# Residual graph convolutions, gated graph recurrence, and pooled node-group MLP

A Trainium2 kernel in raw Bass, and a series of changes to it. Each change is traced through the code, then its result is given.

The kernel runs three phases, each a software pipeline in which every engine executes its own list of steps. Phase A (`run_a`, `step_a`) takes four graphs per step through two graph layers with residual adds and normalisation and leaves the result in `x2`. Phase B (`run_b`, `half_b`) runs `L` gated recurrent graph updates on two alternating sets of four graphs, with TensorE filling PSUM banks, ScalarE applying the gates, and VectorE and Pool doing elementwise work. Phase C (`run_c`, `step_c`) pools eight graphs per step into node groups and applies a two-layer MLP per group. Beyond the order of each engine's own queue, order between instructions comes from counted semaphores: `then_inc` on the producer and `wait_ge` on the consumer, with `a_x2` and `b_x3` as the gates between phases. ScalarE fills `maskT`, which is `[P, B]`, from `P` columns of `bank[5]`, so `B` is 128 and `STEPS_A` is 32.

## The inputs

The reference program's inputs, by name, type and shape:

~~~text
x: float32 [128, 128, 128]
adj: float32 [128, 128, 128]
nodemask: float32 [128, 128]
L0_gnn_W: float32 [128, 128]
L0_gnn_bias: float32 [128]
L0_gnn_prelu_a: float32 []
L1_gnn_weight: float32 [128, 128]
L1_gnn_bias: float32 [128]
L2_gnn_weight: float32 [5, 128, 128]
L2_gnn_w_ih: float32 [384, 128]
L2_gnn_w_hh: float32 [384, 128]
L2_gnn_b_ih: float32 [384]
L2_gnn_b_hh: float32 [384]
L3_gnn_W1: float32 [5, 128, 256]
L3_gnn_b1: float32 [5, 256]
L3_gnn_W2: float32 [5, 256, 128]
L3_gnn_b2: float32 [5, 128]
L3_gnn_fusion_w: float32 [5]
~~~

## The kernel

This version passes the check below. Parts that the changes do not touch are left out, as marked.

~~~python
from contextlib import ExitStack
import concourse.bass as bass
from concourse import mybir
ALU = mybir.AluOpType
ACT = mybir.ActivationFunctionType
F32 = mybir.dt.float32
F32R = mybir.dt.float32r
F16 = mybir.dt.float16
AX_X = mybir.AxisListType.X
P = 128
EPS = 1e-5
RUNS = [[(0, 25)], [(0, 9)], [(0, 1), (9, 6)], [(6, 3), (12, 3)], [(3, 3), (9, 3)]]
SIZES = [sum(n for _, n in runs) for runs in RUNS]
OFFS = [sum(SIZES[:g]) for g in range(len(SIZES))]
SLOTS = sum(SIZES)
NODES = SIZES[0]
NG = len(RUNS)
SQ = [n * n for n in SIZES]
SQ_OFFS = [sum(SQ[:g]) for g in range(NG)]
def graph_stack_kernel(nc, x, adj, nodemask, w0, bias0, prelu_a, w1, bias1, gw, w_ih, w_hh,
                       b_ih, b_hh, l3_w1, l3_b1, l3_w2, l3_b2, fusion_w, out):
    B, N, D = x.shape
    L = gw.shape[0]
    G4 = 4
    STEPS_A = B // G4
    ITERS = B // (2 * G4)
    G8 = 8
    STEPS_C = B // G8
    GATE = 3 * D
    HC = l3_w1.shape[2] // P
    SL8 = G8 * SLOTS
    SMALL = 6 + NG + NG * HC
    assert N == P and D == P
    an_dram = nc.dram_tensor("an_dram", (B, sum(SQ)), F32, kind="Internal").ap()
# ... lines 35 to 38 left out
    with ctx:
        def sem(name):
            return ctx.enter_context(nc.semaphore(name))
        def sb(name, shape, dt=F32, scope=ctx):
            return scope.enter_context(nc.sbuf_tensor(name, shape, dt))
        x2 = sb("x2", [P, B * D])
        ident = sb("ident", [P, P])
        w0_sb = sb("w0_sb", [P, D])
        w1_sb = sb("w1_sb", [P, D])
        bias0_bc = sb("bias0_bc", [P, D])
        bias1_bc = sb("bias1_bc", [P, D])
        alpha = sb("alpha", [P, 1])
        smallT = sb("smallT", [P, SMALL])
        bih, bhh = smallT[:, 0:3], smallT[:, 3:6]
        b2T, b1T = smallT[:, 6:6 + NG], smallT[:, 6 + NG:SMALL]
        brz = sb("brz", [P, 2])
        maskT = sb("maskT", [P, B])
        half = sb("half", [P, G8])
        eps = sb("eps", [P, G8])
        wx_hi = sb("wx_hi", [P, L * GATE], F32R)
        wx_lo = sb("wx_lo", [P, L * GATE], F32R)
        wh_hi = sb("wh_hi", [P, GATE], F32R)
        wh_lo = sb("wh_lo", [P, GATE], F32R)
        v1 = sb("v1", [P, NG * HC * P])
        v2 = sb("v2", [P, NG * HC * P])
        nw = sb("nw", [P, NG])
        nwb2 = sb("nwb2", [P, NG])
        anT = sb("anT", [P, sum(SQ)])
        bank = [ctx.enter_context(nc.psum_tensor(f"bank{i}", [P, 512], F32)) for i in range(6)]
        bank67 = ctx.enter_context(nc.psum_tensor("bank67", [P, 1024], F32))
# ... lines 69 to 83 left out
        ADJ = [sb(f"adj{i}", [P, G4 * N], scope=sa) for i in range(4)]
        X0 = [sb(f"x0_{i}", [P, G4 * D], scope=sa) for i in range(4)]
        ADJT = [sb(f"adjT{i}", [P, G4 * N], scope=sa) for i in range(4)]
# ... lines 87 to 89 left out
        U = sb("u", [P, G4 * D], scope=sa)
        V = sb("v", [P, G4 * D], scope=sa)
# ... lines 92 to 104 left out
        ADJR = [sb(f"adjr{s}", [P, G4 * N], scope=sbb) for s in range(2)]
        A16 = [sb(f"a16_{s}", [P, G4 * N], F16, scope=sbb) for s in range(2)]
        X2S = [sb(f"x2s{s}", [P, G4 * D], scope=sbb) for s in range(2)]
        HT = [sb(f"ht{s}", [P, G4 * N], scope=sbb) for s in range(2)]
        HT_HI = [sb(f"hth{s}", [P, G4 * N], F32R, scope=sbb) for s in range(2)]
        HT_LO = [sb(f"htl{s}", [P, G4 * N], F32R, scope=sbb) for s in range(2)]
        PT_HI = [sb(f"pth{s}", [P, G4 * N], F32R, scope=sbb) for s in range(2)]
        PT_LO = [sb(f"ptl{s}", [P, G4 * N], F32R, scope=sbb) for s in range(2)]
        HN_HI = [sb(f"hnh{s}", [P, G4 * D], F16, scope=sbb) for s in range(2)]
        HN_LO = [sb(f"hnl{s}", [P, G4 * D], F16, scope=sbb) for s in range(2)]
        RT = [sb(f"rt{s}", [P, G4 * N], scope=sbb) for s in range(2)]
        ZW = [sb(f"zw{s}", [P, G4 * N], scope=sbb) for s in range(2)]
        ZH = [sb(f"zh{s}", [P, G4 * N], scope=sbb) for s in range(2)]
        WB = [sb(f"wb{s}", [P, G4 * N], scope=sbb) for s in range(2)]
        YB = [sb(f"yb{s}", [P, G4 * D], scope=sbb) for s in range(2)]
        STB = [sb(f"stb{s}", [P, G4 * 6], scope=sbb) for s in range(2)]
        MVB = [sb(f"mvb{s}", [P, G4 * 2], scope=sbb) for s in range(2)]
        VEB = [sb(f"veb{s}", [P, G4], scope=sbb) for s in range(2)]
        RSB = [sb(f"rsb{s}", [P, G4], scope=sbb) for s in range(2)]
        sbb.close()
        X3S = sb("x3s", [P, G8 * D])
        SP_T = sb("sp_t", [P, SL8])
        HID = [sb(f"hid{c}", [P, SL8]) for c in range(HC)]
        TT = sb("tt", [P, SL8])
        TN = sb("tn", [P, G8 // 2 * P])
        OT = sb("ot", [P, SL8])
        YO = sb("yo", [P, 2 * G8 * D])
        STC = sb("stc", [P, G8 * 6])
        MVC = sb("mvc", [P, 2 * G8 * 2])
        VEC = sb("vec", [P, G8])
        RSC = sb("rsc", [P, 2 * G8])
# ... lines 136 to 162 left out
        def sem2(name):
            return [sem(f"{name}{s}") for s in range(2)]
# ... lines 165 to 182 left out
        def steps_a(role):
            last_lag = 4
            total = STEPS_A + last_lag
            def peeled(k):
                role(k, k % 4, lambda lag: 0 <= k - lag < STEPS_A)
            return peeled, total
        def run_a(eng, role):
            peeled, total = steps_a(role)
            for k in range(4):
                peeled(k)
            with eng.Fori(1, STEPS_A // 4) as j:
                for m in range(4):
                    role(j * 4 + m, m, lambda lag: True)
            for k in range(STEPS_A, total):
                peeled(k)
        items = [(s, l) for l in range(L) for s in range(2)]
        def run_b(eng, half_step):
            def body(it, last):
                for j, (s, l) in enumerate(items):
                    if j + 1 < len(items):
                        first = (*items[j + 1], it)
                    else:
                        first = None if last else (*items[0], it + 1)
                    third = None
                    if j == 0:
                        third = "last" if not (isinstance(it, int) and it == 0) else None
                        third = (1, L - 1, it - 1) if third else None
                        if isinstance(it, int) and it == 0:
                            third = None
                    elif items[j - 1][1] == L - 1:
                        third = (*items[j - 1], it)
                    half_step(first, (s, l, it), third)
            half_step((*items[0], 0), None, None)
            body(0, False)
            with eng.Fori(1, ITERS - 1) as it:
                body(it, False)
            body(ITERS - 1, True)
            half_step(None, None, (1, L - 1, ITERS - 1))
        def run_c(eng, step):
            for k in range(4):
                step(k, k % 2, lambda lag: k - lag >= 0)
            with eng.Fori(2, STEPS_C // 2) as j:
                for m in range(2):
                    step(j * 2 + m, m, lambda lag: True)
            for k in range(STEPS_C, STEPS_C + 2):
                step(k, k % 2, lambda lag: k - lag < STEPS_C)
        def wait_apart(eng, signal, value):
            eng.wait_ge(w_ident, 2)
            eng.wait_ge(signal, value)
        def cols(t, i):
            return t[:, i * P:(i + 1) * P]
        def bc4(t):
            return t[:, :].unsqueeze(1).to_broadcast([P, G4, D])
        def v4(t):
            return t.rearrange("p (s d) -> p s d", s=G4)
        @block.sync
        def _(sp):
            sp.dma_start(sc_raw[:, 0:3 * P].rearrange("p (g d) -> p g d", g=3),
# ... lines 241 to 247 left out
            sp.dma_start(small[3:6, :], b_hh.rearrange("(g p) -> g p", p=P)).then_inc(w_ld_tr, 16)
            sp.dma_start(small[6:6 + NG, :], l3_b2).then_inc(w_ld_tr, 16)
            sp.dma_start(small[6 + NG:SMALL, :], l3_b1.rearrange("g (c p) -> (g c) p", p=P)).then_inc(w_ld_tr, 16)
            sp.dma_start(w0_sb[:, :], w0).then_inc(w_ld_misc, 16)
            sp.dma_start(w1_sb[:, :], w1).then_inc(w_ld_misc, 16)
# ... lines 253 to 255 left out
            def load_a(k, m, has):
                if not has(0):
                    return
                if not (isinstance(k, int) and k < 4):
                    sp.wait_ge(a_w0, k - 3)
                sp.dma_start(v4(ADJ[m][:, :]), adj_nm[:, bass.ds(k * G4, G4), :]).then_inc(a_ld[m], 16)
                sp.dma_start(v4(X0[m][:, :]), x_nm[:, bass.ds(k * G4, G4), :]).then_inc(a_ld[m], 16)
            for k in range(4):
                load_a(k, k, lambda lag: True)
# ... lines 265 to 274 left out
            def load_b(s, it):
                if not (isinstance(it, int) and it == 0):
                    sp.wait_ge(b_t0[s], it)
                    sp.wait_ge(b_hnl[s], L * it - (L - 1))
                    sp.wait_ge(b_a16[s], it)
                q = it * 2 + s
                sp.dma_start(X2S[s][:, :], x2[:, bass.ds(q * G4 * D, G4 * D)]).then_inc(b_ldx[s], 16)
                sp.dma_start(v4(ADJR[s][:, :]), adj_nm[:, bass.ds(q * G4, G4), :]).then_inc(b_lda[s], 16)
            sp.wait_ge(w_v, W_AN)
            sp.dma_start(an_dram, anT[:, :]).then_inc(an_st, 16)
            sp.wait_ge(a_x2, STEPS_A)
            for s in range(2):
                load_b(s, 0)
# ... lines 288 to 321 left out
            for i in range(2):
                sp.wait_ge(c_out[i], 16 * (STEPS_C // 2))
        @block.gpsimd
        def _(pool):
            nc.gpsimd.memset(ident[:, :], 0.0).then_inc(w_ident, 1)
            pool.wait_ge(w_ident, 1)
            nc.gpsimd.affine_select(out=ident[:, :], in_=ident[:, :], compare_op=ALU.not_equal, fill=1.0,
                                    base=0, pattern=[[-1, P]], channel_multiplier=1).then_inc(w_ident, 1)
            nc.gpsimd.memset(half[:, :], -0.5).then_inc(w_consts, 1)
            nc.gpsimd.memset(half53[:, :], -0.5).then_inc(w_consts, 1)
            nc.gpsimd.memset(eps[:, :], EPS).then_inc(w_consts, 1)
            pool.wait_ge(w_consts, 3)
            pool.wait_ge(w_v, W_DEG)
            nc.gpsimd.tensor_tensor(dinv[:, :], deg[:, :], half53[:, :], ALU.pow).then_inc(w_pow, 1)
            def rstd(mv, ve, rs, n, s_mv, at, s_ve, s_rs):
                pool.wait_ge(s_mv, at)
                nc.gpsimd.tensor_tensor(ve[:, :], mv.rearrange("p (s t) -> p s t", t=2)[:, :, 1],
                                        eps[:, 0:n], ALU.add).then_inc(s_ve, 1)
                pool.wait_ge(s_ve, at)
                nc.gpsimd.tensor_tensor(rs, ve[:, :], half[:, 0:n], ALU.pow).then_inc(s_rs, 1)
            def step_a(k, m, has):
                if has(2):
                    pool.wait_ge(a_x1, k - 1)
                    nc.gpsimd.tensor_tensor(v4(X1B[m % 2][:, :]), v4(X1[(m - 2) % 4][:, :]),
                                            bc4(bias1_bc), ALU.add).then_inc(a_x1b, 1)
                if has(1):
                    rstd(MV0[(m - 1) % 2][:, :], VE0, RS0[(m - 1) % 2][:, :], G4, a_mv0, k, a_ve0, a_rs0)
                if has(3):
                    rstd(MV1[(m - 3) % 2][:, :], VE1, RS1[(m - 3) % 2][:, :], G4, a_mv1, k - 2, a_ve1, a_rs1)
            pool.wait_ge(w_ld_misc, 16 * 7)
            run_a(pool, step_a)
            pool.wait_ge(a_x2, STEPS_A)
            for h in range(2):
                w = B // 2 * SLOTS
                nc.gpsimd.memset(n2[:, h * w:(h + 1) * w], 0.0).then_inc(n2_zero, 1)
                nc.gpsimd.memset(mt[:, h * w:(h + 1) * w], 0.0).then_inc(n2_zero, 1)
            def half_b(first, second, third):
                if first:
                    s, l, it = first
                    n1 = it * L + l + 1
                    pool.wait_ge(b_hth[s], n1)
                    nc.gpsimd.tensor_tensor(HT_LO[s][:, :], HT[s][:, :], HT_HI[s][:, :].bitcast(F32),
                                            ALU.subtract).then_inc(b_htl[s], 1)
                if second:
                    s, l, it = second
                    n1 = it * L + l + 1
                    pool.wait_ge(b_z[s], n1)
                    nc.gpsimd.tensor_tensor(ZH[s][:, :], ZW[s][:, :], HT[s][:, :], ALU.mult)\
                      .then_inc(b_zh[s], 1)
                    nc.gpsimd.tensor_scalar(WB[s][:, :], ZW[s][:, :], -1.0, 1.0, ALU.mult, ALU.add)\
                      .then_inc(b_w[s], 1)
                if third:
                    s, l, it = third
                    rstd(MVB[s][:, :], VEB[s], RSB[s][:, :], G4, b_mv[s], it + 1, b_ve[s], b_rs[s])
            run_b(pool, half_b)
            def step_c(k, m, has):
                if has(2):
                    rstd(MVC[:, m * G8 * 2:(m + 1) * G8 * 2], VEC, RSC[:, m * G8:(m + 1) * G8], G8,
                         c_mv, k - 1, c_ve, c_rs)
            run_c(pool, step_c)
        @block.scalar
        def _(act):
            act.wait_ge(w_tr, 1)
            nc.scalar.activation(maskT[:, :], bank[5][:, 0:P], ACT.Copy).then_inc(w_ev, 1)
            nc.scalar.activation(wT[:, 0:3 * P], bank[6][:, 0:3 * P], ACT.Copy).then_inc(w_ev, 1)
            nc.scalar.activation(wT[:, 3 * P:7 * P], bank[4][:, :], ACT.Copy).then_inc(w_ev, 1)
            nc.scalar.activation(wT[:, 7 * P:8 * P], bank[5][:, P:2 * P], ACT.Copy).then_inc(w_ev, 1)
            nc.scalar.activation(smallT[:, :], bank[5][:, 2 * P:2 * P + SMALL], ACT.Copy).then_inc(w_ev, 1)
            nc.scalar.activation(wh_hi[:, :], bank[7][:, 0:3 * P], ACT.Copy).then_inc(w_hi, 1)
            for l in range(L):
                act.wait_ge(w_prod, l + 1)
                nc.scalar.activation(wx_hi[:, l * GATE:(l + 1) * GATE], bank[l][:, 0:GATE], ACT.Copy)\
                  .then_inc(w_hi, 1)
            act.wait_ge(w_v, W_FMX)
            nc.scalar.activation(fw[:, :], fw[:, :], ACT.Exp, bias=fmx[:, 0:1], accum_out=fsum[:, 0:1])\
              .then_inc(w_exp, 1)
            def step_a(k, m, has):
                if has(0):
                    act.wait_ge(a_tadj, k + 1)
                    if has(4):
                        act.wait_ge(a_y1, k - 3)
                    nc.scalar.activation(ADJT[m][:, :], bank[0][:, :], ACT.Copy).then_inc(a_adjT, 1)
                if has(2):
                    act.wait_ge(a_y1, k - 1)
                    nc.scalar.activation(YT1[:, :], bank[3][:, :], ACT.Copy).then_inc(a_yT1, 1)
                if has(0):
                    act.wait_ge(a_y0, k + 1)
                    nc.scalar.activation(YT0[:, :], bank[1][:, :], ACT.Copy).then_inc(a_yT0, 1)
            run_a(act, step_a)
            def half_b(first, second, third):
                if second:
                    s, l, it = second
                    n1 = it * L + l + 1
                    act.wait_ge(b_R[s], n1)
                    nc.scalar.activation(RT[s][:, :], bank[4 * s + 0][:, :], ACT.Sigmoid,
                                         bias=brz[:, 0:1]).then_inc(b_r[s], 1)
                if first:
                    s, l, it = first
                    n1 = it * L + l + 1
                    if l == 0:
                        act.wait_ge(b_ldx[s], 16 * it + 16)
                        nc.scalar.activation(HN_HI[s][:, :], X2S[s][:, :], ACT.Copy).then_inc(b_hnh[s], 1)
                        act.wait_ge(b_t0[s], it + 1)
                        nc.scalar.activation(HT[s][:, :], bank[4 * s + 3][:, :], ACT.Copy)\
                          .then_inc(b_h0[s], 1)
                        act.wait_ge(b_h0[s], it + 1)
                    else:
                        act.wait_ge(b_tp[s], n1 - 1)
                        nc.scalar.activation(HN_HI[s][:, :], bank[4 * s + 3][:, :], ACT.Copy)\
                          .then_inc(b_hnh[s], 1)
                    nc.scalar.activation(HT_HI[s][:, :], HT[s][:, :], ACT.Copy).then_inc(b_hth[s], 1)
                if second:
                    s, l, it = second
                    n1 = it * L + l + 1
                    act.wait_ge(b_Z[s], n1)
                    nc.scalar.activation(ZW[s][:, :], bank[4 * s + 1][:, :], ACT.Sigmoid,
                                         bias=brz[:, 1:2]).then_inc(b_z[s], 1)
                if first:
                    s, l, it = first
                    n1 = it * L + l + 1
                    act.wait_ge(b_at[s], n1)
                    nc.scalar.activation(PT_HI[s][:, :], bank[4 * s + 3][:, :], ACT.Copy)\
                      .then_inc(b_ph[s], 1)
                if second:
                    s, l, it = second
                    n1 = it * L + l + 1
                    act.wait_ge(b_t2[s], n1)
                    nc.scalar.activation(RT[s][:, :], RT[s][:, :], ACT.Tanh, bias=bih[:, 2:3])\
                      .then_inc(b_n[s], 1)
            act.wait_ge(w_v, W_BRZ)
            act.wait_ge(a_x2, STEPS_A)
            run_b(act, half_b)
            def sl(t, g):
                return t.rearrange("p (s c) -> p s c", c=SLOTS)[:, :, OFFS[g]:OFFS[g] + SIZES[g]]
            def step_c(k, m, has):
                if has(1):
                    act.wait_ge(c_n, k)
                    nc.scalar.activation(TN[0:2 * SLOTS, :], bank[4][0:2 * SLOTS, :], ACT.Copy)\
                      .then_inc(c_tn, 1)
                if has(0):
                    act.wait_ge(c_s, k + 1)
                    nc.scalar.activation(SP_T[:, :], bank[0][:, 0:SL8], ACT.Copy).then_inc(c_st, 1)
                if has(1):
                    act.wait_ge(c_o, k)
                    for g in range(NG):
                        nc.scalar.activation(sl(OT[:, :], g), sl(bank[5][:, 0:SL8], g), ACT.Relu,
                                             bias=nwb2[:, g:g + 1], scale=nw[:, g:g + 1]).then_inc(c_ro, 1)
                if has(0):
                    act.wait_ge(c_h[0], k + 1)
                    for g in range(NG):
                        nc.scalar.activation(sl(HID[0][:, :], g), sl(bank[1][:, 0:SL8], g), ACT.Relu,
                                             bias=b1T[:, g * HC:g * HC + 1]).then_inc(c_rh[0], 1)
                    act.wait_ge(c_t, k + 1)
                    nc.scalar.activation(TT[:, :], bank[3][:, 0:SL8], ACT.Copy).then_inc(c_tt, 1)
            for s in range(2):
                act.wait_ge(b_x3[s], ITERS)
            run_c(act, step_c)
        @block.vector
        def _(dve):
            def norm(tile, st, mv, n, s_in, at, s_bs, s_mv):
                wait_apart(dve, s_in, at)
                for i in range(n):
                    last = nc.vector.bn_stats(st[:, 6 * i:6 * i + 6], tile[:, i * D:(i + 1) * D])
                last.then_inc(s_bs, 1)
                wait_apart(dve, s_bs, at)
                for i in range(n):
                    last = nc.vector.bn_aggr(mv[:, 2 * i:2 * i + 2], st[:, 6 * i:6 * i + 6])
                last.then_inc(s_mv, 1)
            def apply(dst, tile, mv, rs, n, s_rs, at, s_out):
                dve.wait_ge(s_rs, at)
                for i in range(n):
                    last = nc.vector.tensor_scalar(dst(i), tile[:, i * D:(i + 1) * D], mv[:, 2 * i:2 * i + 1],
                                                   rs[:, i:i + 1], ALU.subtract, ALU.mult)
                last.then_inc(s_out, 1)
            dve.wait_ge(w_hi, 1)
            nc.vector.tensor_tensor(wh_lo[:, :], bank[7][:, 0:3 * P], wh_hi[:, :].bitcast(F32),
                                    ALU.subtract).then_inc(w_lo, 1)
            for l in range(L):
                dve.wait_ge(w_hi, l + 2)
                sl = slice(l * GATE, (l + 1) * GATE)
                nc.vector.tensor_tensor(wx_lo[:, sl], bank[l][:, 0:GATE], wx_hi[:, sl].bitcast(F32),
                                        ALU.subtract).then_inc(w_lo, 1)
            count = [0]
            def link(ins):
                count[0] += 1
                ins.then_inc(w_v, 1)
                dve.wait_ge(w_v, count[0])
# ... lines 509 to 550 left out
            link(nc.vector.reciprocal(fsum[:, :], fsum[:, :]))
            link(nc.vector.tensor_scalar(nw[:, :], fw[:, :], fsum[:, 0:1], None, ALU.mult))
            link(nc.vector.tensor_tensor(nwb2[:, :], nw[:, :], b2T[:, :], ALU.mult))
            assert count[0] == W_ALL
            dve.wait_ge(w_ld_misc, 16 * 7)
            def step_a(k, m, has):
                if has(2):
                    p = m % 2
                    apply(lambda i: cols(X1[(m - 2) % 4], i), WS0[p], MV0[p], RS0[p], G4, a_rs0, k - 1, a_x1)
                if has(4):
                    p = m % 2
                    apply(lambda i: x2[:, bass.ds(((k - 4) * G4 + i) * D, D)], WS1[p], MV1[p], RS1[p], G4,
                          a_rs1, k - 3, a_x2)
                if has(1):
                    p = (m - 1) % 2
                    dve.wait_ge(a_z0, k)
                    nc.vector.tensor_tensor(v4(U[:, :]), v4(bank[2][:, :]), bc4(bias0_bc), ALU.add)\
                      .then_inc(a_u, 1)
                    dve.wait_ge(a_u, k)
                    nc.vector.tensor_scalar(V[:, :], U[:, :], 0.0, alpha[:, 0:1], ALU.min, ALU.mult)\
                      .then_inc(a_m, 1)
                    dve.wait_ge(a_m, k)
                    nc.vector.scalar_tensor_tensor(V[:, :], U[:, :], 0.0, V[:, :], ALU.max, ALU.add)\
                      .then_inc(a_v, 1)
                    dve.wait_ge(a_v, k)
                    nc.vector.tensor_tensor(WS0[p][:, :], V[:, :], X0[(m - 1) % 4][:, :], ALU.add)\
                      .then_inc(a_w0, 1)
                    norm(WS0[p], ST0, MV0[p], G4, a_w0, k, a_bs0, a_mv0)
                if has(3):
                    p = (m - 3) % 2
                    dve.wait_ge(a_z1, k - 2)
                    dve.wait_ge(a_x1b, k - 2)
                    nc.vector.tensor_tensor(WS1[p][:, :], bank[4][:, :], X1B[p][:, :], ALU.add)\
                      .then_inc(a_w1, 1)
                    norm(WS1[p], ST1, MV1[p], G4, a_w1, k - 2, a_bs1, a_mv1)
            run_a(dve, step_a)
            def half_b(first, second, third):
                if second:
                    s, l, it = second
                    n1 = it * L + l + 1
                    dve.wait_ge(b_r[s], n1)
                    nc.vector.scalar_tensor_tensor(RT[s][:, :], bank[4 * s + 2][:, :], bhh[:, 2:3],
                                                   RT[s][:, :], ALU.add, ALU.mult).then_inc(b_t1[s], 1)
                if first:
                    s, l, it = first
                    n1 = it * L + l + 1
                    if l == 0:
                        dve.wait_ge(b_lda[s], 16 * it + 16)
                        nc.vector.tensor_scalar(A16[s][:, :], ADJR[s][:, :], 0.0, None, ALU.not_equal)\
                          .then_inc(b_a16[s], 1)
                        dve.wait_ge(b_hnh[s], n1)
                        nc.vector.tensor_tensor(HN_LO[s][:, :], X2S[s][:, :], HN_HI[s][:, :], ALU.subtract)\
                          .then_inc(b_hnl[s], 1)
                    else:
                        dve.wait_ge(b_hnh[s], n1)
                        nc.vector.tensor_tensor(HN_LO[s][:, :], bank[4 * s + 3][:, :], HN_HI[s][:, :],
                                                ALU.subtract).then_inc(b_hnl[s], 1)
                if second:
                    s, l, it = second
                    n1 = it * L + l + 1
                    dve.wait_ge(b_t1[s], n1)
                    dve.wait_ge(b_I[s], n1)
                    nc.vector.tensor_tensor(RT[s][:, :], bank[4 * s + 3][:, :], RT[s][:, :], ALU.add)\
                      .then_inc(b_t2[s], 1)
                if first:
                    s, l, it = first
                    n1 = it * L + l + 1
                    dve.wait_ge(b_ph[s], n1)
                    nc.vector.tensor_tensor(PT_LO[s][:, :], bank[4 * s + 3][:, :],
                                            PT_HI[s][:, :].bitcast(F32), ALU.subtract).then_inc(b_pl[s], 1)
                if third:
                    s, l, it = third
                    q = it * 2 + s
                    apply(lambda i: x2[:, bass.ds((q * G4 + i) * D, D)], YB[s], MVB[s], RSB[s], G4,
                          b_rs[s], it + 1, b_x3[s])
                if second:
                    s, l, it = second
                    n1 = it * L + l + 1
                    dve.wait_ge(b_n[s], n1)
                    dve.wait_ge(b_w[s], n1)
                    nc.vector.tensor_tensor(RT[s][:, :], RT[s][:, :], WB[s][:, :], ALU.mult)\
                      .then_inc(b_q[s], 1)
                    dve.wait_ge(b_q[s], n1)
                    nc.vector.tensor_tensor(HT[s][:, :], RT[s][:, :], ZH[s][:, :], ALU.add)\
                      .then_inc(b_h[s], 1)
                    if l == L - 1:
                        q = it * 2 + s
                        dve.wait_ge(b_tp[s], n1)
                        for i in range(G4):
                            last = nc.vector.scalar_tensor_tensor(
                                cols(YB[s], i), cols(bank[4 * s + 3], i), maskT[:, bass.ds(q * G4 + i, 1)],
                                x2[:, bass.ds((q * G4 + i) * D, D)], ALU.mult, ALU.add)
                        last.then_inc(b_y[s], 1)
                        norm(YB[s], STB[s], MVB[s], G4, b_y[s], it + 1, b_bs[s], b_mv[s])
            run_b(dve, half_b)
            def step_c(k, m, has):
# ... lines 647 to 652 left out
                        last = nc.vector.bn_stats(STC[:, 6 * i:6 * i + 6],
                                                  x2[:, bass.ds(((k - 2) * G8 + i) * D, D)])
                    last.then_inc(c_bs, 1)
                    wait_apart(dve, c_bs, k - 1)
                    for i in range(G8):
                        last = nc.vector.bn_aggr(MVC[:, (m * G8 + i) * 2:(m * G8 + i) * 2 + 2],
                                                 STC[:, 6 * i:6 * i + 6])
                    last.then_inc(c_mv, 1)
                if has(0):
                    dve.wait_ge(c_h[1], k + 1)
                    for g in range(NG):
                        v = HID[1][:, :].rearrange("p (s c) -> p s c", c=SLOTS)
                        pv = bank[2][:, 0:SL8].rearrange("p (s c) -> p s c", c=SLOTS)
                        nc.vector.tensor_scalar(v[:, :, OFFS[g]:OFFS[g] + SIZES[g]],
                                                pv[:, :, OFFS[g]:OFFS[g] + SIZES[g]],
                                                b1T[:, g * HC + 1:g * HC + 2], 0.0, ALU.add, ALU.max)\
                          .then_inc(c_rh[1], 1)
                if has(2):
                    dve.wait_ge(c_rs, k - 1)
                    if has(4):
                        dve.wait_ge(c_out[m], (k - m) * 8 - 16)
# ... lines 674 to 680 left out
                if has(1):
                    ov = OT[:, :].rearrange("p (s c) -> p s c", c=SLOTS)
                    dve.wait_ge(c_ro, NG * k)
                    done = 0
                    for g in range(1, NG):
                        at = OFFS[g]
                        for n0, cnt in RUNS[g]:
                            if done:
                                dve.wait_ge(c_add, (k - 1) * ADDS + done)
                            nc.vector.tensor_tensor(ov[:, :, n0:n0 + cnt], ov[:, :, n0:n0 + cnt],
                                                    ov[:, :, at:at + cnt], ALU.add).then_inc(c_add, 1)
                            at += cnt
                            done += 1
            run_c(dve, step_c)
        @block.tensor
        def _(pe):
# ... lines 697 to 713 left out
            pe.wait_ge(w_ld_misc, 16 * 7)
            def four(dst, lhs, rhs, signal):
                for i in range(G4):
                    last = mm(cols(dst, i), lhs(i), rhs(i), start=True, stop=True)
                last.then_inc(signal, 1)
            def step_a(k, m, has):
                if has(0):
# ... lines 721 to 726 left out
                if has(2):
                    pe.wait_ge(a_x1, k - 1)
                    mp = (m - 2) % 4
                    four(bank[3], lambda i: cols(X1[mp], i), lambda i: cols(ADJT[mp], i), a_y1)
# ... lines 731 to 744 left out
            def split(dst, w_h, w_l, col, h, lo, start, stop, mid=None):
                mm(dst[:, :], w_h[:, col:col + P], h[:, :], start=start, stop=False)
                mm(dst[:, :], w_l[:, col:col + P], h[:, :], start=False, stop=False)
                if mid:
                    mid()
                return mm(dst[:, :], w_h[:, col:col + P], lo[:, :], start=False, stop=stop)
            def half_b(first, second, third):
                if second:
                    s, l, it = second
                    split(bank[4 * s + 3], wx_hi, wx_lo, l * GATE + 2 * P, PT_HI[s], PT_LO[s], True, True)\
                        .then_inc(b_I[s], 1)
                if first:
                    s, l, it = first
                    n1 = it * L + l + 1
                    if l == 0:
                        pe.wait_ge(b_ldx[s], 16 * it + 16)
                        if not (isinstance(it, int) and it == 0):
                            pe.wait_ge(b_y[s], it)
                        for i in range(G4):
                            last = nc.tensor.transpose(cols(bank[4 * s + 3], i), cols(X2S[s], i), ident[:, :])
                        last.then_inc(b_t0[s], 1)
                if second:
                    s, l, it = second
                    split(bank[4 * s + 1], wx_hi, wx_lo, l * GATE + P, PT_HI[s], PT_LO[s], False, True)\
                        .then_inc(b_Z[s], 1)
                if first:
                    s, l, it = first
                    n1 = it * L + l + 1
                    if l == 0:
                        pe.wait_ge(b_a16[s], it + 1)
                        pe.wait_ge(b_h0[s], it + 1)
                    pe.wait_ge(b_hnl[s], n1)
                    for i in range(G4):
                        mm(cols(bank[4 * s + 3], i), cols(HN_HI[s], i), cols(A16[s], i), start=True, stop=False)
                        last = mm(cols(bank[4 * s + 3], i), cols(HN_LO[s], i), cols(A16[s], i),
                                  start=False, stop=True)
                    last.then_inc(b_at[s], 1)
                    pe.wait_ge(b_hth[s], n1)
                    lo = [lambda: pe.wait_ge(b_htl[s], n1), None, None]
                    for b, g in ((0, 0), (1, 1), (2, 2)):
                        split(bank[4 * s + b], wh_hi, wh_lo, g * P, HT_HI[s], HT_LO[s], True, g == 2, lo[b])
                    pe.wait_ge(b_ph[s], n1)
                    split(bank[4 * s + 0], wx_hi, wx_lo, l * GATE, PT_HI[s], PT_LO[s], False, True,
                          lambda: pe.wait_ge(b_pl[s], n1)).then_inc(b_R[s], 1)
                if second:
                    s, l, it = second
                    n1 = it * L + l + 1
                    pe.wait_ge(b_h[s], n1)
                    for i in range(G4):
                        last = nc.tensor.transpose(cols(bank[4 * s + 3], i), cols(HT[s], i), ident[:, :])
                    last.then_inc(b_tp[s], 1)
            pe.wait_ge(a_x2, STEPS_A)
            run_b(pe, half_b)
            def sl(t, g):
                return t.rearrange("p (s c) -> p s c", c=SLOTS)[:, :, OFFS[g]:OFFS[g] + SIZES[g]]
            W2 = 2 * SLOTS
            def step_c(k, m, has):
# ... lines 802 to 820 left out
                    last.then_inc(c_s, 1)
                if has(1):
                    pe.wait_ge(c_tn, k)
                    for i in range(G8 // 2):
                        last = mm(bank[5][:, i * W2:(i + 1) * W2], TN[0:W2, i * P:(i + 1) * P],
                                  n2[0:W2, bass.ds(((k - 1) * (G8 // 2) + i) * W2, W2)], start=True, stop=True)
                    last.then_inc(c_o, 1)
                if has(0):
                    pe.wait_ge(c_st, k + 1)
                    for c in range(HC):
                        for g in range(NG):
                            last = mm(sl(bank[1 + c][:, 0:SL8], g), v1[:, (g * HC + c) * P:(g * HC + c + 1) * P],
                                      sl(SP_T[:, :], g), start=True, stop=True)
                        last.then_inc(c_h[c], 1)
                    for g in range(NG):
                        for c in range(HC):
                            pe.wait_ge(c_rh[c], NG * k + g + 1)
                            last = mm(sl(bank[3][:, 0:SL8], g), v2[:, (g * HC + c) * P:(g * HC + c + 1) * P],
                                      sl(HID[c][:, :], g), start=c == 0, stop=c == HC - 1)
                    last.then_inc(c_t, 1)
            pe.wait_ge(l3_ld, 16 * L3_LOADS)
            for s in range(2):
                pe.wait_ge(b_x3[s], ITERS)
            run_c(pe, step_c)
W_BRZ, W_FMX, W_DEG, W_AN, W_ALL = 1, 3, 8, 12, 15
ADDS = sum(len(r) for r in RUNS[1:])
L3_LOADS = sum(len(r) for r in RUNS) + 2 * NG
_INS = ['x', 'adj', 'nodemask', 'L0_gnn_W', 'L0_gnn_bias', 'L0_gnn_prelu_a', 'L1_gnn_weight', 'L1_gnn_bias',
        'L2_gnn_weight', 'L2_gnn_w_ih', 'L2_gnn_w_hh', 'L2_gnn_b_ih', 'L2_gnn_b_hh', 'L3_gnn_W1', 'L3_gnn_b1',
        'L3_gnn_W2', 'L3_gnn_b2', 'L3_gnn_fusion_w']
def kernel(**inputs):
# ... lines 852 to 857 left out
    for name in _INS:
# ... lines 859 to 862 left out
        args.append(nc.dram_tensor(f"in_{name}_dram", a.shape, _mybir.dt.from_np(a.dtype), kind="ExternalInput").ap())
    shape = tuple(inputs['x'].shape)
    args.append(nc.dram_tensor("out_0_dram", shape, _mybir.dt.float32, kind="ExternalOutput").ap())
# ... lines 866 to 869 left out
~~~

## The check

Each version is built for the chip and then run in the instruction-level simulator with its race detector on. The run must end, and the outputs must be finite and agree with the reference within bounds. A version can fail by a data race (a PSUM bank conflict among them), a semaphore race, a deadlock, NaN or inf, wrong values, a read of memory that it has not written, or a refusal by the build. The simulator fills memory that was never written with NaN and refuses most reads of bytes that still belong to an earlier tile.

## Change 1, to the kernel above

~~~diff
--- before.py
+++ after.py
@@ -334,6 +334,7 @@
             pool.wait_ge(w_v, W_DEG)
             nc.gpsimd.tensor_tensor(dinv[:, :], deg[:, :], half53[:, :], ALU.pow).then_inc(w_pow, 1)
             def rstd(mv, ve, rs, n, s_mv, at, s_ve, s_rs):
+                pool.wait_ge(s_rs, at - 1)
                 pool.wait_ge(s_mv, at)
                 nc.gpsimd.tensor_tensor(ve[:, :], mv.rearrange("p (s t) -> p s t", t=2)[:, :, 1],
                                         eps[:, 0:n], ALU.add).then_inc(s_ve, 1)
@@ -573,6 +574,8 @@
                     nc.vector.scalar_tensor_tensor(V[:, :], U[:, :], 0.0, V[:, :], ALU.max, ALU.add)\
                       .then_inc(a_v, 1)
                     dve.wait_ge(a_v, k)
+                    if has(3):
+                        dve.wait_ge(a_x1, k - 2)
                     nc.vector.tensor_tensor(WS0[p][:, :], V[:, :], X0[(m - 1) % 4][:, :], ALU.add)\
                       .then_inc(a_w0, 1)
                     norm(WS0[p], ST0, MV0[p], G4, a_w0, k, a_bs0, a_mv0)
@@ -580,6 +583,8 @@
                     p = (m - 3) % 2
                     dve.wait_ge(a_z1, k - 2)
                     dve.wait_ge(a_x1b, k - 2)
+                    if has(5):
+                        dve.wait_ge(a_x2, k - 4)
                     nc.vector.tensor_tensor(WS1[p][:, :], bank[4][:, :], X1B[p][:, :], ALU.add)\
                       .then_inc(a_w1, 1)
                     norm(WS1[p], ST1, MV1[p], G4, a_w1, k - 2, a_bs1, a_mv1)
~~~

The change adds a `pool.wait_ge` on `s_rs` at the start of `rstd`, and DVE waits on `a_x1` and `a_x2` ahead of the writes of `WS0[p]` and `WS1[p]`. Two things are to be checked: whether every added wait asks for a count that earlier work can reach without it, and whether `a_x1` at `k - 2` and `a_x2` at `k - 4` cover the last `apply` that read the buffer.

`rstd` runs on Pool, and its `pow` raises `s_rs` once per call. The call with count `at` is the `at`-th on its semaphore: `a_rs0` gets `k` from step 1, `a_rs1` gets `k - 2` from step 3, `b_rs[s]` gets `it + 1`, `c_rs` gets `k - 1` from step 2. Calls already ahead in Pool's queue therefore reach `at - 1`. On DVE, step `k - 1` leaves `a_x1` at `k - 2` and `a_x2` at `k - 4`, both from its own earlier `apply`. Inside the `Fori` of `run_a` `has(5)` is true already at step 4, where the wait asks for 0. No added wait needs later work.

Step `k` writes `WS0[p]` for item `k - 1`. The previous item in that buffer is `k - 3`, read by the `apply` of step `k - 1`, which raises `a_x1` to `k - 2`. `WS1[p]` takes item `k - 3` after `k - 5`, whose reader in step `k - 1` raises `a_x2` to `k - 4`. The fourth instruction of each `apply` carries the signal, and the Trainium skill's PSUM page calls this queue strict FIFO, so each count covers the whole read.

Verdict: it passes the check.

Result: the version passed the check.

## Change 2, on top of change 1

~~~diff
--- before.py
+++ after.py
@@ -219,9 +219,9 @@
             body(ITERS - 1, True)
             half_step(None, None, (1, L - 1, ITERS - 1))
         def run_c(eng, step):
-            for k in range(4):
-                step(k, k % 2, lambda lag: k - lag >= 0)
-            with eng.Fori(2, STEPS_C // 2) as j:
+            for k in range(2):
+                step(k, k, lambda lag: k - lag >= 0)
+            with eng.Fori(1, STEPS_C // 2) as j:
                 for m in range(2):
                     step(j * 2 + m, m, lambda lag: True)
             for k in range(STEPS_C, STEPS_C + 2):
@@ -588,6 +588,10 @@
                     nc.vector.tensor_tensor(WS1[p][:, :], bank[4][:, :], X1B[p][:, :], ALU.add)\
                       .then_inc(a_w1, 1)
                     norm(WS1[p], ST1, MV1[p], G4, a_w1, k - 2, a_bs1, a_mv1)
+                if has(4):
+                    p = m % 2
+                    apply(lambda i: x2[:, bass.ds(((k - 4) * G4 + i) * D, D)], WS1[p], MV1[p], RS1[p], G4,
+                          a_rs1, k - 3, a_x2)
             run_a(dve, step_a)
             def half_b(first, second, third):
                 if second:
~~~

The change peels two steps instead of four in `run_c` and adds an `apply` from `WS1[p]` into `x2` at the end of the DVE `step_a`. Two things are to be checked: whether steps 2 and 3 of `run_c` are right with every `has(lag)` true, and whether `a_x2` reaches `STEPS_A` only when all of `x2` has been written.

Steps 2 and 3 now come from the `Fori` at `j` = 1. Among the printed lags 0, 1, 2 and 4, only `has(4)` changes there, and `dve.wait_ge(c_out[m], (k - m) * 8 - 16)` asks for 0 at both steps. The printed lines hold.

DVE's `step_a` now calls the `x2` `apply` twice under `has(4)`, and each call raises `a_x2`. The count is 2(k - 3) after step `k`: 32 after step 19, with items 16 to 31 still unwritten, and 48 after step 27. SP's `load_a` for step 31 waits for `a_w0` at 28, the `WS0[1]` sum of step 28. Past it, `sp.wait_ge(a_x2, STEPS_A)` holds nothing, and `load_b(0, 0)` sends its DMA into `X2S[0]`. `X2S` is opened in a scope of its own, `sbb`, as the phase A buffers are in `sa`; separate scopes let the phases share space, so this DMA can land on `step_a` scratch. In step 28 the `bn_stats` of `norm` still has to read `WS0[1]`, and nothing orders the DMA behind it.

The doubling also weakens `dve.wait_ge(a_x2, k - 4)`: at step 33 it asks for 29, reached in step 18. That overwrite of `WS1[0]` comes five steps after step 28.

Verdict: it fails with a data race.

Result: the version failed with a data race.

~~~text
RaceCondition: Single-core race (core 0)
WRITE(x2s0) without proper synchronization with prior op READ(ws0_1) which is DVE instruction #904, but this WRITE is only synchronized with DVE instructions through #903. The current op is SDMA packets on HWDGE queue of SP (qSPDynamicHW) engines 0,1,2,3,4,5,6,7,8,9,10,11,12,13,14,15 (#82 on engine 0).
Prior Instruction I-1445 : DVE BNStats wait:S[a_w0]>=R[DVE_tmp_1382] out=[dt.float32@st0_set:[[24, 128], [1, 6]]] in=[dt.float32@ws0_1_set:[[512, 128], [1, 128]]] 
Current Instruction I-137 :  SP DMACopy wait:S[a_x2]>=32 out=[dt.float32@x2s0_set:[[512, 128], [1, 512]]] in=[dt.float32@x2_set:[[16384, 128], [1, 512]]] queue=qSPDynamicHW mode=Copy oob_is_err=True cce_op=AluOpType.bypass single_packet=False ant_dge_precooked=False  update:S[b_ldx0]+=16
  Fil
~~~

## Change 3, to the kernel above

~~~diff
--- before.py
+++ after.py
@@ -219,16 +219,16 @@
             body(ITERS - 1, True)
             half_step(None, None, (1, L - 1, ITERS - 1))
         def run_c(eng, step):
-            for k in range(4):
-                step(k, k % 2, lambda lag: k - lag >= 0)
-            with eng.Fori(2, STEPS_C // 2) as j:
+            for k in range(2):
+                step(k, k, lambda lag: k - lag >= 0)
+            with eng.Fori(1, STEPS_C // 2) as j:
                 for m in range(2):
                     step(j * 2 + m, m, lambda lag: True)
             for k in range(STEPS_C, STEPS_C + 2):
                 step(k, k % 2, lambda lag: k - lag < STEPS_C)
         def wait_apart(eng, signal, value):
+            eng.wait_ge(signal, value)
             eng.wait_ge(w_ident, 2)
-            eng.wait_ge(signal, value)
         def cols(t, i):
             return t[:, i * P:(i + 1) * P]
         def bc4(t):
@@ -467,8 +467,8 @@
                         nc.scalar.activation(sl(OT[:, :], g), sl(bank[5][:, 0:SL8], g), ACT.Relu,
                                              bias=nwb2[:, g:g + 1], scale=nw[:, g:g + 1]).then_inc(c_ro, 1)
                 if has(0):
-                    act.wait_ge(c_h[0], k + 1)
                     for g in range(NG):
+                        act.wait_ge(c_h[0], NG * k + g + 1)
                         nc.scalar.activation(sl(HID[0][:, :], g), sl(bank[1][:, 0:SL8], g), ACT.Relu,
                                              bias=b1T[:, g * HC:g * HC + 1]).then_inc(c_rh[0], 1)
                     act.wait_ge(c_t, k + 1)
@@ -583,6 +583,10 @@
                     nc.vector.tensor_tensor(WS1[p][:, :], bank[4][:, :], X1B[p][:, :], ALU.add)\
                       .then_inc(a_w1, 1)
                     norm(WS1[p], ST1, MV1[p], G4, a_w1, k - 2, a_bs1, a_mv1)
+                if has(4):
+                    p = m % 2
+                    apply(lambda i: x2[:, bass.ds(((k - 4) * G4 + i) * D, D)], WS1[p], MV1[p], RS1[p], G4,
+                          a_rs1, k - 3, a_x2)
             run_a(dve, step_a)
             def half_b(first, second, third):
                 if second:
~~~

The change shortens the peel in `run_c`, swaps the waits in `wait_apart`, waits on `c_h[0]` per group, and adds an `apply` into `x2` after the second `norm` in `step_a`. Two things are to be checked: whether `a_x2` reaches `STEPS_A` only once all of `x2` is written, and whether the tensor engine raises `c_h[0]` to `NG * k + g + 1` for each group.

The `has(4)` block at the start of DVE's `step_a` stays, and a second copy follows the last `norm`. Both raise `a_x2`, so it stands at 2(k - 3) after step `k`. `STEPS_A` is 32, which is reached after step 19 with only items 0 to 15 in `x2`. On SP, `load_a` for step 31 waits for `a_w0` at 28, which the `WS0[1]` sum of step 28 raises. By then `a_x2` is past 48, so `sp.wait_ge(a_x2, STEPS_A)` lets `load_b(0, 0)` through. Its DMA fills `X2S[0]`, opened in the scope `sbb`, whose space can be that of the `step_a` scratch in `sa`, while the `bn_stats` of step 28 has yet to read `WS0[1]`. No semaphore orders the two.

TensorE signals `last.then_inc(c_h[c], 1)` once per step, so step 0 gives `c_h[0]` = 1. ScalarE's group 1 waits for 2. TensorE then waits for `c_rh[0]` at 2, which only ScalarE's group 1 raises, so step 1 never starts. That circle lies in `run_c`, behind the `b_x3` waits; the overwrite in phase A is met first.

Verdict: it fails with a data race.

Result: the version failed with a data race.

~~~text
RaceCondition: Single-core race (core 0)
WRITE(x2s0) without proper synchronization with prior op READ(ws0_1) which is DVE instruction #904, but this WRITE is only synchronized with DVE instructions through #903. The current op is SDMA packets on HWDGE queue of SP (qSPDynamicHW) engines 0,1,2,3,4,5,6,7,8,9,10,11,12,13,14,15 (#82 on engine 0).
Prior Instruction I-1449 : DVE BNStats wait:S[w_ident]>=2 out=[dt.float32@st0_set:[[24, 128], [1, 6]]] in=[dt.float32@ws0_1_set:[[512, 128], [1, 128]]] 
Current Instruction I-137 :  SP DMACopy wait:S[a_x2]>=32 out=[dt.float32@x2s0_set:[[512, 128], [1, 512]]] in=[dt.float32@x2_set:[[16384, 128], [1, 512]]] queue=qSPDynamicHW mode=Copy oob_is_err=True cce_op=AluOpType.bypass single_packet=False ant_dge_precooked=False  update:S[b_ldx0]+=16
~~~

## Change 4, on top of change 1

~~~diff
--- before.py
+++ after.py
@@ -219,9 +219,9 @@
             body(ITERS - 1, True)
             half_step(None, None, (1, L - 1, ITERS - 1))
         def run_c(eng, step):
-            for k in range(4):
-                step(k, k % 2, lambda lag: k - lag >= 0)
-            with eng.Fori(2, STEPS_C // 2) as j:
+            for k in range(2):
+                step(k, k, lambda lag: k - lag >= 0)
+            with eng.Fori(1, STEPS_C // 2) as j:
                 for m in range(2):
                     step(j * 2 + m, m, lambda lag: True)
             for k in range(STEPS_C, STEPS_C + 2):
@@ -468,8 +468,8 @@
                         nc.scalar.activation(sl(OT[:, :], g), sl(bank[5][:, 0:SL8], g), ACT.Relu,
                                              bias=nwb2[:, g:g + 1], scale=nw[:, g:g + 1]).then_inc(c_ro, 1)
                 if has(0):
-                    act.wait_ge(c_h[0], k + 1)
                     for g in range(NG):
+                        act.wait_ge(c_h[0], NG * k + g + 1)
                         nc.scalar.activation(sl(HID[0][:, :], g), sl(bank[1][:, 0:SL8], g), ACT.Relu,
                                              bias=b1T[:, g * HC:g * HC + 1]).then_inc(c_rh[0], 1)
                     act.wait_ge(c_t, k + 1)
@@ -558,10 +558,6 @@
                 if has(2):
                     p = m % 2
                     apply(lambda i: cols(X1[(m - 2) % 4], i), WS0[p], MV0[p], RS0[p], G4, a_rs0, k - 1, a_x1)
-                if has(4):
-                    p = m % 2
-                    apply(lambda i: x2[:, bass.ds(((k - 4) * G4 + i) * D, D)], WS1[p], MV1[p], RS1[p], G4,
-                          a_rs1, k - 3, a_x2)
                 if has(1):
                     p = (m - 1) % 2
                     dve.wait_ge(a_z0, k)
@@ -588,6 +584,10 @@
                     nc.vector.tensor_tensor(WS1[p][:, :], bank[4][:, :], X1B[p][:, :], ALU.add)\
                       .then_inc(a_w1, 1)
                     norm(WS1[p], ST1, MV1[p], G4, a_w1, k - 2, a_bs1, a_mv1)
+                if has(4):
+                    p = m % 2
+                    apply(lambda i: x2[:, bass.ds(((k - 4) * G4 + i) * D, D)], WS1[p], MV1[p], RS1[p], G4,
+                          a_rs1, k - 3, a_x2)
             run_a(dve, step_a)
             def half_b(first, second, third):
                 if second:
@@ -664,8 +664,8 @@
                                                  STC[:, 6 * i:6 * i + 6])
                     last.then_inc(c_mv, 1)
                 if has(0):
-                    dve.wait_ge(c_h[1], k + 1)
                     for g in range(NG):
+                        dve.wait_ge(c_h[1], NG * k + g + 1)
                         v = HID[1][:, :].rearrange("p (s c) -> p s c", c=SLOTS)
                         pv = bank[2][:, 0:SL8].rearrange("p (s c) -> p s c", c=SLOTS)
                         nc.vector.tensor_scalar(v[:, :, OFFS[g]:OFFS[g] + SIZES[g]],
@@ -832,11 +832,10 @@
                     last.then_inc(c_o, 1)
                 if has(0):
                     pe.wait_ge(c_st, k + 1)
-                    for c in range(HC):
-                        for g in range(NG):
-                            last = mm(sl(bank[1 + c][:, 0:SL8], g), v1[:, (g * HC + c) * P:(g * HC + c + 1) * P],
-                                      sl(SP_T[:, :], g), start=True, stop=True)
-                        last.then_inc(c_h[c], 1)
+                    for g in range(NG):
+                        for c in range(HC):
+                            mm(sl(bank[1 + c][:, 0:SL8], g), v1[:, (g * HC + c) * P:(g * HC + c + 1) * P],
+                               sl(SP_T[:, :], g), start=True, stop=True).then_inc(c_h[c], 1)
                     for g in range(NG):
                         for c in range(HC):
                             pe.wait_ge(c_rh[c], NG * k + g + 1)
~~~

The change shortens the peel in `run_c`, signals and awaits `c_h` per group with the `mm` loops interchanged, and moves the `apply` into `x2` to the end of `step_a`. Two things are to be checked: whether reads of one group in `bank[1]` and `bank[2]` are safe beside `mm` writes of later groups, and whether the `a_x2` wait at `k - 4` still covers the moved `apply`.

Each `mm` of the first layer now raises `c_h[c]`, five per step and `c`, and ScalarE waits for `NG * k + g + 1` before group `g`. In step 0 its first wait asks for 1, which proves only the group 0 `mm` into `bank[1]`. TensorE goes straight on with groups 1 to 4, all writing the same `bank[1]` on all 128 partitions; group 4 starts at column `OFFS[4]` = 47. No line makes TensorE wait for ScalarE's read before these writes: the `c_rh` waits come only in the following loop. The columns are disjoint, but the Trainium skill's PSUM page says that two engines on one bank and quadrant at once collide whichever bytes they touch, with no arbitration. ScalarE's read of group 0 can meet TensorE's write of group 4. `bank[2]` is exposed to DVE in the same way.

The moved `apply` raises `a_x2` to `k - 3` at the end of step `k`. The wait for `k - 4` in step `k` asks for the call of step `k - 1`, the last reader of the buffer, so it still covers it: at step 33 it needs 29, which step 32 gives.

Verdict: it fails with a data race.

Result: the version failed with a data race.

~~~text
PsumBankConflict: PSUM bank conflict (core 0): Activation READ(bank1) and the earlier PE WRITE(bank1) both use PSUM bank 1, partitions 0-31, and nothing orders them: the earlier instruction is PE instruction #5603 and engine Activation is only synchronized with PE instructions through #5595. Two engines may not access one 2048-byte PSUM bank within the same 32-partition quadrant at the same time, reads included and whether or not their bytes overlap (here partitions 0-127 on PE and 0-127 on Activation): the bank is one single-ported RAM per partition and the hardware does not arbitrate. On trn2 the NEFF runs to completion and NRT reports TRAINIUM_NC_ERROR_TYPE_PSUM_COLLISION (NRT_EXEC_COMPLETED_WITH_ERR, code 1004), a colliding read can return corrupted data and a colliding Activation or DVE write is mostly dropped; measured for every pairing of a PE write, an Activation read or write and a DVE read or write in one block, clean across quadrants and across banks. Order the two with a semaphore wait, or put them on different banks. (neuron-cc's scheduler fences such pairs, in a pass concourse does not run; Tile serializes the accesses to each PSUM bank.)
[cut]
~~~

## Change 5, to the kernel above

~~~diff
--- before.py
+++ after.py
@@ -219,16 +219,16 @@
             body(ITERS - 1, True)
             half_step(None, None, (1, L - 1, ITERS - 1))
         def run_c(eng, step):
-            for k in range(4):
-                step(k, k % 2, lambda lag: k - lag >= 0)
-            with eng.Fori(2, STEPS_C // 2) as j:
+            for k in range(2):
+                step(k, k, lambda lag: k - lag >= 0)
+            with eng.Fori(1, STEPS_C // 2) as j:
                 for m in range(2):
                     step(j * 2 + m, m, lambda lag: True)
             for k in range(STEPS_C, STEPS_C + 2):
                 step(k, k % 2, lambda lag: k - lag < STEPS_C)
         def wait_apart(eng, signal, value):
+            eng.wait_ge(signal, value)
             eng.wait_ge(w_ident, 2)
-            eng.wait_ge(signal, value)
         def cols(t, i):
             return t[:, i * P:(i + 1) * P]
         def bc4(t):
@@ -467,8 +467,8 @@
                         nc.scalar.activation(sl(OT[:, :], g), sl(bank[5][:, 0:SL8], g), ACT.Relu,
                                              bias=nwb2[:, g:g + 1], scale=nw[:, g:g + 1]).then_inc(c_ro, 1)
                 if has(0):
-                    act.wait_ge(c_h[0], k + 1)
                     for g in range(NG):
+                        act.wait_ge(c_h[0], NG * k + g + 1)
                         nc.scalar.activation(sl(HID[0][:, :], g), sl(bank[1][:, 0:SL8], g), ACT.Relu,
                                              bias=b1T[:, g * HC:g * HC + 1]).then_inc(c_rh[0], 1)
                     act.wait_ge(c_t, k + 1)
@@ -557,10 +557,6 @@
                 if has(2):
                     p = m % 2
                     apply(lambda i: cols(X1[(m - 2) % 4], i), WS0[p], MV0[p], RS0[p], G4, a_rs0, k - 1, a_x1)
-                if has(4):
-                    p = m % 2
-                    apply(lambda i: x2[:, bass.ds(((k - 4) * G4 + i) * D, D)], WS1[p], MV1[p], RS1[p], G4,
-                          a_rs1, k - 3, a_x2)
                 if has(1):
                     p = (m - 1) % 2
                     dve.wait_ge(a_z0, k)
@@ -573,6 +569,8 @@
                     nc.vector.scalar_tensor_tensor(V[:, :], U[:, :], 0.0, V[:, :], ALU.max, ALU.add)\
                       .then_inc(a_v, 1)
                     dve.wait_ge(a_v, k)
+                    if has(3):
+                        dve.wait_ge(a_x1, k - 2)
                     nc.vector.tensor_tensor(WS0[p][:, :], V[:, :], X0[(m - 1) % 4][:, :], ALU.add)\
                       .then_inc(a_w0, 1)
                     norm(WS0[p], ST0, MV0[p], G4, a_w0, k, a_bs0, a_mv0)
@@ -583,6 +581,10 @@
                     nc.vector.tensor_tensor(WS1[p][:, :], bank[4][:, :], X1B[p][:, :], ALU.add)\
                       .then_inc(a_w1, 1)
                     norm(WS1[p], ST1, MV1[p], G4, a_w1, k - 2, a_bs1, a_mv1)
+                if has(4):
+                    p = m % 2
+                    apply(lambda i: x2[:, bass.ds(((k - 4) * G4 + i) * D, D)], WS1[p], MV1[p], RS1[p], G4,
+                          a_rs1, k - 3, a_x2)
             run_a(dve, step_a)
             def half_b(first, second, third):
                 if second:
@@ -659,8 +661,8 @@
                                                  STC[:, 6 * i:6 * i + 6])
                     last.then_inc(c_mv, 1)
                 if has(0):
-                    dve.wait_ge(c_h[1], k + 1)
                     for g in range(NG):
+                        dve.wait_ge(c_h[1], NG * k + g + 1)
                         v = HID[1][:, :].rearrange("p (s c) -> p s c", c=SLOTS)
                         pv = bank[2][:, 0:SL8].rearrange("p (s c) -> p s c", c=SLOTS)
                         nc.vector.tensor_scalar(v[:, :, OFFS[g]:OFFS[g] + SIZES[g]],
@@ -827,11 +829,10 @@
                     last.then_inc(c_o, 1)
                 if has(0):
                     pe.wait_ge(c_st, k + 1)
-                    for c in range(HC):
-                        for g in range(NG):
-                            last = mm(sl(bank[1 + c][:, 0:SL8], g), v1[:, (g * HC + c) * P:(g * HC + c + 1) * P],
-                                      sl(SP_T[:, :], g), start=True, stop=True)
-                        last.then_inc(c_h[c], 1)
+                    for g in range(NG):
+                        for c in range(HC):
+                            mm(sl(bank[1 + c][:, 0:SL8], g), v1[:, (g * HC + c) * P:(g * HC + c + 1) * P],
+                               sl(SP_T[:, :], g), start=True, stop=True).then_inc(c_h[c], 1)
                     for g in range(NG):
                         for c in range(HC):
                             pe.wait_ge(c_rh[c], NG * k + g + 1)
~~~

The change shortens the peel in `run_c`, swaps the waits in `wait_apart`, makes `c_h` per group, adds an `a_x1` wait, and moves the `apply` into `x2` later in `step_a`. Two things are to be checked: whether the moved `apply` finishes reading `WS1[p]` before the next step overwrites it, and whether each `c_h[c]` count matches the group whose columns are then read.

At the end of step `k` the moved `apply` reads `WS1[m % 2]`, and step `k + 1` writes that buffer. Up to step 32 the `has(1)` block lies between, and its waits on `a_u`, `a_m` and `a_v` wait for DVE instructions issued after the `apply`. `STEPS_A` is 32, so at step 33 `has(1)` is false, and the added `a_x1` wait goes with it. Step 33 issues the four `X1` instructions and then writes `WS1[0]` behind `a_z1` and `a_x1b` at 31. Pool's 31st `a_x1b` needs `a_x1` at 31, from the start of step 32, ahead of the `apply` that ends it. The read is signalled through `a_x2`, and covered too by the later `a_x1` at 32, and no wait here asks for either. The overwrite is unordered. VectorE's queue is strict FIFO and four instructions stand between, but the check's race detector still demands a semaphore for this order.

`c_h[c]` rises once per `mm`, so `NG * k + g + 1` names the right group. Yet later groups still write `bank[1]` and `bank[2]` while the first is read, a PSUM bank collision. That lies in `run_c`, after phase A.

Verdict: it fails with a data race.

Result: the version failed with a data race.

~~~text
RaceCondition: Single-core race (core 0)
WRITE(ws1_0) without proper synchronization with prior op READ(ws1_0) which is DVE instruction #937, but this WRITE is only synchronized with DVE instructions through #932.
Prior Instruction I-1762 : DVE TensorScalarPtr wait:S[a_rs1]>=29 out=[dt.float32@x2_set+14336:[[16384, 128], [1, 128]]] in=[dt.float32@ws1_0_set:[[512, 128], [1, 128]], dt.float32@mv1_0_set:[[8, 128], [1, 1]], dt.float32@rs1_0_set:[[4, 128], [1, 1]]] op0=AluOpType.subtract reverse0=False op1=AluOpType.mult reverse1=False apply_transpose=False is_tensor_scalar_addr=False is_scalar_tensor_tensor=False is_tensor_tensor_scan=False negate_second_output=False 
[cut]
~~~
